# A change to a kernel

A Trainium2 kernel in Tile for eight cores. Each change is traced through the code before it is run; then its result is given, and at the end why.

## The inputs

From the reference program:

~~~python
kernel_name = 'mk_conv_seq_d2_conv_nhwc96_6575f0'
~~~

The reference program's inputs, by name, type and shape, before any split over the cores:

~~~text
x: bfloat16 [4, 128, 96, 96]
L0_conv_g_w: bfloat16 [64, 128]
L0_conv_g_b: bfloat16 [64]
L0_conv_theta_w: bfloat16 [64, 128]
L0_conv_theta_b: bfloat16 [64]
L0_conv_phi_w: bfloat16 [64, 128]
L0_conv_phi_b: bfloat16 [64]
L0_conv_W_w: bfloat16 [128, 64]
L0_conv_W_b: bfloat16 [128]
L0_conv_bn_gamma: bfloat16 [128]
L0_conv_bn_beta: bfloat16 [128]
L0_conv_bn_mean: bfloat16 [128]
L0_conv_bn_var: bfloat16 [128]
L1_conv_g_w: bfloat16 [64, 128]
L1_conv_g_b: bfloat16 [64]
L1_conv_theta_w: bfloat16 [64, 128]
L1_conv_theta_b: bfloat16 [64]
L1_conv_phi_w: bfloat16 [64, 128]
L1_conv_phi_b: bfloat16 [64]
L1_conv_W_w: bfloat16 [128, 64]
L1_conv_W_b: bfloat16 [128]
L1_conv_bn_gamma: bfloat16 [128]
L1_conv_bn_beta: bfloat16 [128]
L1_conv_bn_mean: bfloat16 [128]
L1_conv_bn_var: bfloat16 [128]
~~~

## The kernel

This version passes the check below.

~~~python
import concourse.bass as bass
import concourse.tile as tile
from concourse import mybir
from concourse.libnrt import (
    PhysicalAddress,
    get_dma_mask_from_physical,
    logical_to_physical_core_id,
)
from concourse.masks import make_identity
BF16 = mybir.dt.bfloat16
F32 = mybir.dt.float32
ALU = mybir.AluOpType
AX = mybir.AxisListType
ACTF = mybir.ActivationFunctionType
ENG = mybir.EngineType
C, CI, H, W = 128, 64, 96, 96
HQ = 48 * 96
SHIFT = 32.0
GW = 66
PIECES = [[0, 1, 2], [3, 4], [5, 6, 7, 8]]
PIECE_OF = {t: k for k, ts in enumerate(PIECES) for t in ts}
PIECE_W = [len(t) * (128 + GW) for t in PIECES]
HALF = [0, 1, 0, 1, 0, 1, 0, 1, 0]
CHUNKS = [[(512 * c, 512) for c in range(9)], [(512 * c, 512) for c in range(8)] + [(4096, 256), (4352, 256)]]
SPLIT = [(0, 1), (0, 1, 2)]
LAST = (1, 9)
def part_of(v):
    l, ch, side, t = v
    if ch not in SPLIT[l]:
        return (l, ch, 0)
    return (l, ch, side if l == 0 else int(t >= 5))
def input_shard_spec():
    return {}
def half_of(side, t):
    return 1 if (side == 1 and t == 0) else HALF[t]
def make_groups():
    seq = [(0, 0, 0, 0), (0, 1, 0, 0), (0, 0, 0, 1), (0, 0, 0, 2), (0, 1, 0, 1), (0, 1, 0, 2)]
    def add(l, chs, side, tiles):
        for ch in chs:
            seq.extend((l, ch, side, t) for t in tiles)
    for pr in ((3, 4), (5, 6), (7, 8)):
        add(0, (0, 1), 0, pr)
    add(0, (0, 1), 1, (0, 1, 2))
    for pr in ((3, 4), (5, 6), (7, 8)):
        add(0, (0, 1), 1, pr)
    def full(l, ch):
        add(l, (ch,), 0, range(1, 9))
        seq.extend([(l, ch, 1, 0), (l, ch, 0, 0)])
        add(l, (ch,), 1, range(1, 9))
    for ch in range(2, 9):
        full(0, ch)
    for ch in SPLIT[1]:
        add(1, (ch,), 0, (1, 2, 3, 4))
        seq.extend([(1, ch, 1, 0), (1, ch, 0, 0)])
        add(1, (ch,), 1, (1, 2, 3, 4))
    add(1, SPLIT[1], 0, range(5, 9))
    add(1, SPLIT[1], 1, range(5, 9))
    for ch in range(3, 8):
        full(1, ch)
    groups = [[[seq[0]]]]
    rest = seq[1:]
    groups += [[[v] for v in rest[i:i + 2]] for i in range(0, len(rest), 2)]
    lo, hi = [], []
    for ch in (8, 9):
        lo += [(1, ch, 0, t) for t in (0, 2, 4, 6, 8)] + [(1, ch, 1, t) for t in (2, 4, 6, 8)]
        hi += [(1, ch, 1, t) for t in (0, 1, 3, 5, 7)] + [(1, ch, 0, t) for t in (1, 3, 5, 7)]
    groups += [[lo[j:j + 2], hi[j:j + 2]] for j in range(0, 18, 2)]
    return groups
def kernel(tc, ins, outs):
    nc = tc.nc
    out = outs[0]
    x_in = ins["x"]
    all8 = [list(range(8))]
    with (
        tc.sbuf_pool(name="const", bufs=1) as cp,
        tc.sbuf_pool(name="work", bufs=2) as wp,
        tc.sbuf_pool(name="pp", bufs=16) as pp,
        tc.psum_pool(name="ps_s", bufs=2) as ps_s,
        tc.psum_pool(name="ps_acc", bufs=1) as ps_acc,
        tc.psum_pool(name="ps_m", bufs=2) as ps_m,
    ):
        xs = cp.tile([C, HQ], BF16, name="xs")
        ov = cp.tile([C, 8, HQ + 2], BF16, name="ov")
        ones = cp.tile([128, 1], BF16, name="ones")
        okt = cp.tile([128, 80], F32, name="okt")
        bad = cp.tile([1, 1], mybir.dt.int32, name="bad")
        th = cp.tile([128, HQ], BF16, name="th")
        own = [[cp.tile([128, PIECE_W[k]], BF16, name=f"own{l}_{k}") for k in range(3)] for l in range(2)]
        rcv = [[cp.tile([128, PIECE_W[k]], BF16, name=f"rcv{l}_{k}") for k in range(3)] for l in range(2)]
        rca = [cp.tile([128, 128], BF16, name=f"rca{l}") for l in range(2)]
        phc = [[[cp.tile([128, len(PIECES[k]) * 128], BF16, name=f"phc{l}_{s}_{k}") for k in range(3)] for s in range(2)] for l in range(2)]
        rcps = cp.tile([128, 2, 10, 4], F32, name="rcps")
        negc = cp.tile([128, 1], F32, name="negc")
        warm = cp.tile([128, 1], F32, name="warm")
        ident = cp.tile([128, 128], BF16, name="ident")
        aa = [cp.tile([128, 128], BF16, name=f"aa{l}") for l in range(2)]
        zz = cp.tile([128, 512], BF16, name="zz")
        mhalf = cp.tile([128, 2], F32, name="mhalf")
        veps = cp.tile([128, 2], F32, name="veps")
        rstd = cp.tile([128, 2], F32, name="rstd")
        mean = [cp.tile([128, 1], F32, name=f"mean{l}") for l in range(2)]
        wts = cp.tile([128, 2, 384], BF16, name="wts")
        tbfs = cp.tile([128, 2], F32, name="tbfs")
        wTs = cp.tile([64, 2, 128], BF16, name="wTs")
        beffs = cp.tile([128, 2], F32, name="beffs")
        prm = []
        for l in range(2):
            prm.append({
                "tw": cp.tile([64, 128], BF16, name=f"tw{l}"),
                "pw": cp.tile([64, 128], BF16, name=f"pw{l}"),
                "gw": cp.tile([64, 128], BF16, name=f"gw{l}"),
                "tb": cp.tile([128, 1], BF16, name=f"tb{l}"),
                "ww": cp.tile([128, 64], BF16, name=f"ww{l}"),
                "gb": cp.tile([64, 1], BF16, name=f"gb{l}"),
                "bn": cp.tile([128, 5], BF16, name=f"bn{l}"),
                "wt": wts[:, l, :],
                "tbf": tbfs[:, l:l + 1],
                "inv": cp.tile([128, 1], F32, name=f"inv{l}"),
                "wsc": cp.tile([128, 64], BF16, name=f"wsc{l}"),
                "wT": wTs[:, l, :],
                "dlt": cp.tile([128, 1], F32, name=f"dlt{l}"),
                "beff": beffs[:, l:l + 1],
            })
        def wload(eng, l):
            g = lambda n: ins[f"L{l}_conv_{n}"][:]
            eng.dma_start(out=prm[l]["tw"][:], in_=g("theta_w"))
            eng.dma_start(out=prm[l]["pw"][:], in_=g("phi_w"))
            eng.dma_start(out=prm[l]["gw"][:], in_=g("g_w"))
        def bload(eng, l):
            g = lambda n: ins[f"L{l}_conv_{n}"][:]
            for h in range(2):
                eng.dma_start(out=prm[l]["tb"][h * 64:(h + 1) * 64, :], in_=g("theta_b")[:, None])
        def eload(eng, l):
            g = lambda n: ins[f"L{l}_conv_{n}"][:]
            eng.dma_start(out=prm[l]["ww"][:], in_=g("W_w"))
            eng.dma_start(out=prm[l]["gb"][:], in_=g("g_b")[:, None])
            for j, nm in enumerate(["W_b", "bn_gamma", "bn_beta", "bn_mean", "bn_var"]):
                eng.dma_start(out=prm[l]["bn"][:, j:j + 1], in_=g(nm)[:, None])
        nc.vector.memset(zz[:], 0.0)
        g0 = lambda nm: ins[f"L0_conv_{nm}"][:]
        nc.gpsimd.dma_start(out=prm[0]["tw"][:], in_=g0("theta_w"))
        make_identity(nc, ident[:])
        nc.scalar.dma_start(out=prm[0]["pw"][:], in_=g0("phi_w"))
        nc.scalar.dma_start(out=prm[0]["gw"][:], in_=g0("g_w"))
        with tc.manual_schedule(engines={ENG.SP}):
            for k in range(3):
                for arm in tc.SwitchCoreId([ENG.SP], n=128):
                    r = arm.logical % 8
                    src = x_in[r // 2, :, (r % 2) * 48 + 16 * k:(r % 2) * 48 + 16 * k + 16, :].rearrange("c h w -> c (h w)")
                    nc.sync.dma_start(out=xs[:, k * 1536:(k + 1) * 1536], in_=src)
                if k == 0:
                    bload(nc.sync, 0)
            eload(nc.sync, 0)
            wload(nc.sync, 1)
            bload(nc.sync, 1)
            eload(nc.sync, 1)
        nc.vector.memset(negc[:], -SHIFT)
        nc.vector.memset(rcps[:], 1.0)
        nc.vector.memset(ov[:, :, HQ:HQ + 2], 1.0)
        nc.vector.memset(ones[:], 1.0)
        for l in range(2):
            for k in range(3):
                nc.gpsimd.memset(own[l][k][:, len(PIECES[k]) * 128:], 1.0)
        nc.gpsimd.memset(mhalf[:], -0.5)
        def m_tile(shape, dt, name):
            return ps_m.tile(shape, dt, name=name, tag="m")
        dup = lambda v: v.unsqueeze(1).to_broadcast([128, 2, 64])
        def prep_phi(l):
            d = prm[l]
            pt = m_tile([128, 64], BF16, "pt")
            nc.tensor.transpose(pt[:], d["pw"][:], ident[0:64, 0:64])
            nc.vector.tensor_copy(d["wt"][:, 128:256].rearrange("p (a b) -> p a b", a=2), dup(pt[:]))
            nc.vector.tensor_copy(d["wt"][:, 0:64], d["wt"][:, 128:192])
        def prep_theta(l, pt=None):
            d = prm[l]
            act = pt is not None
            if not act:
                pt = m_tile([128, 64], BF16, "pt")
            nc.tensor.transpose(pt[:], d["tw"][:], ident[0:64, 0:64])
            if act:
                for j in range(2):
                    nc.scalar.activation(d["wt"][:, 256 + 64 * j:320 + 64 * j], pt[:], ACTF.Copy)
            else:
                nc.vector.tensor_copy(d["wt"][:, 256:384].rearrange("p (a b) -> p a b", a=2), dup(pt[:]))
                nc.vector.tensor_copy(d["tbf"][:], d["tb"][:])
        def prep_g(l, pt=None):
            d = prm[l]
            act = pt is not None
            if not act:
                pt = m_tile([128, 64], BF16, "pt")
            nc.tensor.transpose(pt[:], d["gw"][:], ident[0:64, 0:64])
            if act:
                nc.scalar.activation(d["wt"][:, 64:128], pt[:], ACTF.Copy)
            else:
                nc.vector.tensor_copy(d["wt"][:, 64:128], pt[:])
        def prep_bn():
            gp = nc.gpsimd
            for l in range(2):
                gp.tensor_scalar(out=veps[:, l:l + 1], in0=prm[l]["bn"][:, 4:5], scalar1=1.0, scalar2=1e-5, op0=ALU.mult, op1=ALU.add)
            gp.tensor_tensor(out=rstd[:], in0=veps[:], in1=mhalf[:], op=ALU.pow)
            for l in range(2):
                d = prm[l]
                bn = d["bn"]
                gp.tensor_tensor(out=d["inv"][:], in0=rstd[:, l:l + 1], in1=bn[:, 1:2], op=ALU.mult)
                gp.tensor_scalar(out=d["wsc"][:], in0=d["ww"][:], scalar1=d["inv"][:, 0:1], scalar2=1.0, op0=ALU.mult, op1=ALU.mult)
                gp.tensor_tensor(out=d["dlt"][:], in0=bn[:, 0:1], in1=bn[:, 3:4], op=ALU.subtract)
                gp.tensor_tensor(out=d["dlt"][:], in0=d["dlt"][:], in1=d["inv"][:], op=ALU.mult)
                gp.tensor_tensor(out=d["beff"][:], in0=d["dlt"][:], in1=bn[:, 2:3], op=ALU.add)
        def prep_wt(l):
            d = prm[l]
            pw = m_tile([64, 128], BF16, "pw")
            nc.tensor.transpose(pw[:], d["wsc"][:], ident[:])
            nc.vector.tensor_copy(d["wT"][:], pw[:])
        def prep_beff(l):
            d = prm[l]
            pb = m_tile([128, 1], F32, "pb")
            nc.tensor.matmul(pb[:], lhsT=d["wT"][:], rhs=d["gb"][:], start=True, stop=True)
            nc.vector.tensor_add(d["beff"][:], d["beff"][:], pb[:])
        def theta_mm(l, ch, ps):
            nc.tensor.matmul(ps, lhsT=prm[l]["wt"][:, 256:384], rhs=xs[:, ch * 512:(ch + 1) * 512], start=True, stop=True)
        def theta(l, ch):
            pth = m_tile([128, 512], F32, "pth")
            theta_mm(l, ch, pth[:])
            nc.vector.tensor_scalar(out=th[:, ch * 512:(ch + 1) * 512], in0=pth[:], scalar1=prm[l]["tbf"][:, 0:1], scalar2=None, op0=ALU.add)
        def pcol(t):
            k = PIECE_OF[t]
            return k, PIECES[k].index(t)
        def pool2(dst, ps):
            nc.vector.tensor_reduce(
                out=dst.rearrange("p (r j) -> p r j", j=16),
                in_=ps.rearrange("p (r a j b) -> p r j a b", a=2, b=2, j=16),
                axis=AX.XY, op=ALU.max)
        def conv_mm(l, t, ps, w0):
            rb, cg = divmod(t, 3)
            xt = xs[:].rearrange("c (h w) -> c h w", w=W)[:, rb * 16:(rb + 1) * 16, cg * 32:(cg + 1) * 32]
            nc.tensor.matmul(ps, lhsT=prm[l]["wt"][:, w0:w0 + 128], rhs=xt, start=True, stop=True)
        def conv_pool(l, t, ps):
            k, j = pcol(t)
            pool2(own[l][k][:, j * 128:(j + 1) * 128], ps)
        def conv(l, t, ps):
            conv_mm(l, t, ps, HALF[t] * 64)
            conv_pool(l, t, ps)
        def conv_a(l, ps):
            conv_mm(l, 0, ps, 128)
            conv_a_pool(l, ps)
        def conv_a_pool(l, ps):
            pool2(aa[l][:], ps)
            nc.vector.tensor_reduce(out=mean[l][:], in_=aa[l][:], axis=AX.X, op=ALU.add)
            sub(l, phc[l][0][0][0:64, 0:128], aa[l][0:64, :], 0, 64)
        def sub(l, dst, src, p0=0, p1=128):
            nc.vector.tensor_scalar(out=dst, in0=src, scalar1=128.0, scalar2=mean[l][p0:p1, 0:1], op0=ALU.mult, op1=ALU.subtract)
        def center(l, t0, t1):
            k, j0 = pcol(t0)
            _, j1 = pcol(t1)
            sl = slice(j0 * 128, (j1 + 1) * 128)
            sub(l, phc[l][0][k][:, sl], own[l][k][:, sl])
        def g_transpose(l, k, act=False, tag="m"):
            nt = len(PIECES[k])
            pgt = (ps_m if tag == "m" else ps_acc).tile([128, nt, 64], F32, name="pgt", tag=tag)
            for j, t in enumerate(PIECES[k]):
                gs = slice(64 - HALF[t] * 64, 128 - HALF[t] * 64)
                nc.tensor.matmul(pgt[:, j, :], lhsT=own[l][k][:, j * 128:(j + 1) * 128], rhs=ident[:, gs], start=True, stop=True)
            off = nt * 128
            gv = own[l][k][:, off:off + nt * GW].rearrange("p (n e) -> p n e", e=GW)
            if act:
                nc.scalar.activation(gv[:, :, 0:64], pgt[:], ACTF.Copy)
            else:
                nc.vector.tensor_copy(gv[:, :, 0:64], pgt[:])
        def gsl(l, side, t):
            k, j = pcol(t)
            off = len(PIECES[k]) * 128 + j * GW
            return (own if side == 0 else rcv)[l][k][:, off:off + 65]
        def phl(l, side, t):
            k, j = pcol(t)
            h = half_of(side, t)
            return phc[l][side][k][h * 64:(h + 1) * 64, j * 128:(j + 1) * 128]
        shared = [r[:] for rr in rcv for r in rr] + [r[:] for r in rca] + [ov[:]]
        with tc.collective(replica_groups=all8, shared_outs=shared, sems=16) as cc:
            def pair_mask(ps):
                return get_dma_mask_from_physical(ps, ps ^ 1)
            pair_bits = bin(get_dma_mask_from_physical(0, 1)).count("1")
            sent = set()
            def exchange(l, k):
                sent.add((l, k))
                sem = cc.sems[l * 3 + k]
                for arm in tc.SwitchCoreId([ENG.Pool], n=128):
                    ps = arm.pa.phys
                    pa = PhysicalAddress.from_phys(ps ^ 1)
                    kw = dict(remote_sem=sem, pid=pa.pnc, routing_id=pa.rid, dma_engine_mask=pair_mask(ps))
                    cc.remote_dma(rcv[l][k][:], own[l][k][:], **kw)
                    if k == 0:
                        cc.remote_dma(rca[l][64:128, :], own[l][0][0:64, 0:128], **kw)
            def receive(l, k):
                assert (l, k) in sent
                sem = cc.sems[l * 3 + k]
                acq = [rcv[l][k][:]] + ([rca[l][64:128, :]] if k == 0 else [])
                cc.wait_inc(sem, pair_bits * len(acq), acquire=acq)
                nt = len(PIECES[k])
                if k == 0:
                    sub(l, phc[l][1][0][64:128, 0:128], rca[l][64:128, :], 64, 128)
                c0 = 128 if k == 0 else 0
                sub(l, phc[l][1][k][:, c0:nt * 128], rcv[l][k][:, c0:nt * 128])
            def send_out(ch):
                sem = cc.sems[6 + ch]
                q0, qn = CHUNKS[1][ch]
                sl = slice(q0, q0 + qn)
                fl = slice(q0, q0 + qn + (2 if ch == 9 else 0))
                dst = out.rearrange("b c (t h) w -> c b t (h w)", t=2)
                src = ov[:].rearrange("p (b t) q -> p b t q", t=2)
                last = ch == 9
                for arm in tc.SwitchCoreId([ENG.Pool, ENG.SP] + [ENG.Activation] * last, n=256):
                    lg = arm.logical
                    base = lg - lg % 8
                    r = lg % 8
                    nid = arm.node_id_4 & 1
                    phys = [logical_to_physical_core_id(base + q, nid, trn_type="TRN2") for q in range(8)]
                    if r == 0:
                        tot = sum(bin(get_dma_mask_from_physical(phys[q], phys[0])).count("1") for q in range(1, 8))
                        cc.wait_inc(sem, tot, acquire=[ov[:, 1:8, fl]])
                        for t in range(2):
                            eng = nc.scalar if last and t else nc.sync
                            eng.dma_start(out=dst[:, :, t, sl], in_=src[:, :, t, sl])
                    else:
                        pa = PhysicalAddress.from_phys(phys[0])
                        cc.remote_dma(ov[:, r, fl], ov[:, 0, fl], remote_sem=sem, pid=pa.pnc, routing_id=pa.rid,
                                      dma_engine_mask=get_dma_mask_from_physical(phys[r], phys[0]))
            groups = make_groups()
            n = len(groups)
            s_ps, p_sb = {}, {}
            received = set()
            total = {}
            for g in groups:
                for b in g:
                    for v in b:
                        total[part_of(v)] = total.get(part_of(v), 0) + 1
            def early_receive(*key):
                if key not in received:
                    received.add(key)
                    receive(*key)
            def ensure(i):
                if i >= n:
                    return
                for b in groups[i]:
                    for (l, ch, side, t) in b:
                        need = ("theta", l, CHUNKS[l][ch][0] // 512)
                        late = [k for k, v in enumerate(tasks) if v[3] == need]
                        if late:
                            tasks.pop(late[0])[2]()
            def ensure_rx(i):
                for l, ch, side, t in (v for g in groups[i:i + 1] for b in g for v in b):
                    if side == 1:
                        early_receive(l, PIECE_OF[t])
            def width(g):
                return len(g[0]) * CHUNKS[g[0][0][0]][g[0][0][1]][1]
            def qk(i):
                g = groups[i]
                nb = 2
                s = ps_s.tile([128, nb, 512], F32, name=f"s{nb}", tag=f"s{nb}")
                s_ps[i] = s
                cols = max(len(b) for b in g)
                for c in range(cols):
                    for j, b in enumerate(g):
                        if c >= len(b):
                            continue
                        l, ch, side, t = b[c]
                        q0, qn = CHUNKS[l][ch]
                        h = half_of(side, t)
                        nc.tensor.matmul(s[:, j, c * qn:(c + 1) * qn], lhsT=phl(l, side, t),
                                         rhs=th[h * 64:(h + 1) * 64, q0:q0 + qn], start=True, stop=True)
            pvq = []
            def ex(i):
                g = groups[i]
                nb = 2
                w = width(g)
                p = pp.tile([128, nb, 512], BF16, name=f"p{nb}", tag=f"p{nb}")
                s = s_ps.pop(i)
                for j0, j1 in ([(0, 1), (1, 2)] if i == n - 1 else [(0, len(g))]):
                    nc.scalar.activation(p[:, j0:j1, 0:w], s[:, j0:j1, 0:w], ACTF.Exp, bias=-SHIFT, scale=1.0 / 128)
                for j, b in enumerate(g):
                    for c, v in enumerate(b):
                        pvq.append((v, p, j, c))
            accs, done, ys = {}, {}, {}
            tasks = []
            def pv(entry):
                (l, ch, side, t), p, j, c = entry
                q0, qn = CHUNKS[l][ch]
                key = part_of(entry[0])
                if key not in accs:
                    accs[key] = [ps_acc.tile([128, 4, 65], F32, name=f"acc{h}", tag=f"acc{h}") for h in range(1 if (l, ch) == LAST else 2)]
                    done[key] = 0
                acc = accs[key]
                k = done[key]
                done[key] += 1
                g1 = gsl(l, side, t)
                for qt in range(qn // 128):
                    if len(acc) == 1:
                        nc.tensor.matmul(acc[0][:, qt, :], lhsT=p[:, j, c * qn + qt * 128:c * qn + (qt + 1) * 128], rhs=g1,
                                         start=(k == 0 and qt == 0), stop=(done[key] == total[key]), skip_group_check=True)
                        continue
                    for h in range(2):
                        nc.tensor.matmul(acc[h][:, qt, :], lhsT=p[h * 64:(h + 1) * 64, j, c * qn + qt * 128:c * qn + (qt + 1) * 128],
                                         rhs=g1[h * 64:(h + 1) * 64, :],
                                         start=(k == 0 and qt == 0), stop=(done[key] == total[key]),
                                         skip_group_check=True)
                return done[key] == total[key]
            parts = {}
            def norm(key):
                l, ch, seg = key
                a0, a1 = accs[key][0], accs[key][-1]
                nq = CHUNKS[l][ch][1] // 128
                if (l, ch) == LAST:
                    t0 = a0
                elif ch in SPLIT[l] and seg == 0:
                    t0 = wp.tile([128, 4, 65], F32, name="part", tag="part", bufs=3)
                    parts[l, ch] = t0
                else:
                    t0 = wp.tile([128, 4, 65], F32, name="t0", tag="t0")
                if (l, ch) in parts and seg == 1:
                    nc.vector.tensor_add(t0[:], parts[l, ch][:], a0[:])
                elif t0 is not a0:
                    nc.vector.tensor_copy(t0[:, 0:nq, :], a0[:, 0:nq, :])
                if t0 is not a0:
                    nc.vector.tensor_add(t0[:, 0:nq, :], t0[:, 0:nq, :], a1[:, 0:nq, :])
                if ch in SPLIT[l] and seg == 0:
                    return False
                r = rcps[:, l, ch, 0:nq]
                nc.vector.reciprocal(r, t0[:, 0:nq, 64])
                y = wp.tile([128, 4, 64], BF16, name="y", tag="y")
                nc.vector.tensor_mul(y[:, 0:nq, :], t0[:, 0:nq, 0:64], r.unsqueeze(2).to_broadcast([128, nq, 64]))
                ys[(l, ch)] = y
                if (l, ch) == LAST:
                    flag()
                return True
            def flag():
                rv = rcps[:].rearrange("p a b c -> p (a b c)")
                nc.vector.tensor_scalar(out=okt[:], in0=rv, scalar1=1e-30, scalar2=None, op0=ALU.is_ge)
                nc.vector.scalar_tensor_tensor(out=okt[:], in0=rv, scalar=1e30, in1=okt[:], op0=ALU.is_le, op1=ALU.mult)
            def flag2():
                nc.vector.tensor_reduce(out=ov[:, 0, HQ:HQ + 1], in_=okt[:], axis=AX.X, op=ALU.min)
            def transp(l, ch):
                y = ys[(l, ch)]
                nq = CHUNKS[l][ch][1] // 128
                pt = m_tile([64, 4, 128], BF16, "pty")
                for qt in range(nq):
                    nc.tensor.transpose(pt[:, qt, :], y[:, qt, :], ident[:])
                yt = wp.tile([64, 512], BF16, name="yt", tag="yt")
                nc.vector.tensor_copy(yt[:, 0:nq * 128], pt[:, 0:nq, :].rearrange("p a b -> p (a b)"))
                ys[(l, ch)] = yt
                if (l, ch) == LAST:
                    flag2()
            def wconv(l, ch):
                yt = ys.pop((l, ch))
                q0, qn = CHUNKS[l][ch]
                po = m_tile([128, 512], F32, "po")
                nc.tensor.matmul(po[:, 0:qn], lhsT=prm[l]["wT"][:], rhs=yt[:, 0:qn], start=True, stop=True)
                sl = slice(q0, q0 + qn)
                dst = xs[:, sl] if l == 0 else ov[:, 0, sl]
                nc.vector.scalar_tensor_tensor(out=dst, in0=po[:, 0:qn], scalar=prm[l]["beff"][:, 0:1], in1=xs[:, sl], op0=ALU.add, op1=ALU.add)
                if l == 1:
                    send_out(ch)
            def conv_task(t):
                conv(1, t, m_tile([128, 512], F32, "pph")[:])
                if t in (2, 4, 6, 8):
                    center(1, t - 1, t)
            def conv_a_task():
                conv_a(1, m_tile([128, 512], F32, "pph")[:])
            def g_task(k):
                g_transpose(1, k)
                exchange(1, k)
            now = [0]
            def chain(pr, *steps):
                (delay, fn, *key), rest = steps[0], steps[1:]
                def run():
                    fn()
                    if rest:
                        chain(pr, *rest)
                tasks.append((pr, now[0] + delay, run, key[0] if key else None))
            def finish_chunk(key, i):
                now[0] = i
                if not norm(key):
                    return
                l, ch, _ = key
                steps = [(2, lambda: transp(l, ch)), (2, lambda: wconv(l, ch))]
                th_step = (2, lambda: theta(1, ch), ("theta", 1, ch))
                if l == 1:
                    if ch >= 8:
                        steps = [(2, steps[0][1]), (1, steps[1][1])]
                    chain(-1 if ch >= 8 else 0, *steps)
                    return
                chain(-1 if ch == 8 else 0, *steps)
                kv = {2: ["a", 0, 1, 2], 5: [3, 4], 8: [5, 6, 7, 8]}.get(ch)
                if kv:
                    kvs = [(1, conv_a_task if t == "a" else lambda t=t: conv_task(t)) for t in kv] + [(2, lambda: g_task(ch // 3))]
                    if ch < 8:
                        pass
                    kvs[0] = (6, kvs[0][1])
                    chain({2: 0.8, 5: 0.1, 8: -1}[ch], *kvs)
                tasks.append((1, i + 6, th_step[1], th_step[2]))
            def l1_soon(i):
                return n > i + 6 and groups[i + 6][0][0][0] == 1
            def run_tasks(i, cap):
                now[0] = i
                for k in range(cap):
                    ready = [j for j, t in enumerate(tasks) if t[1] <= i]
                    if not ready:
                        return k
                    tasks.pop(min(ready, key=lambda j: (tasks[j][0], j)))[2]()
                return cap
            with tc.manual_schedule(engines={ENG.PE, ENG.Activation, ENG.DVE, ENG.Pool}):
                nc.scalar.activation(warm[:], negc[:], ACTF.Exp, bias=-SHIFT, scale=1.0)
                wz = [ps_s.tile([128, 2, 512], F32, name="s2", tag="s2") for _ in range(2)]
                def warm_up(k):
                    for j in range(k):
                        nc.tensor.matmul(wz[j % 2][:, 0, :], lhsT=zz[:, 0:128], rhs=zz[:], start=True, stop=True)
                warm_up(5)
                prep_phi(0)
                warm_up(2)
                banks = {}
                nka = [0]
                def mm(t, tag):
                    if tag == "m":
                        ps = m_tile([128, 512], F32, "pka")
                    else:
                        ps = ps_acc.tile([128, 512], F32, name=f"k{tag}", tag=tag)
                    banks[t] = ps
                    if t == "a":
                        conv_mm(0, 0, ps[:], 128)
                    else:
                        conv_mm(0, t, ps[:], HALF[t] * 64)
                def pool(t):
                    if t == "a":
                        conv_a_pool(0, banks[t][:])
                    else:
                        conv_pool(0, t, banks[t][:])
                def theta_pe(ch):
                    ps = m_tile([128, 512], F32, "pth")
                    theta_mm(0, ch, ps[:])
                    banks["t", ch] = ps
                def theta_act(ch):
                    nc.scalar.activation(th[:, ch * 512:(ch + 1) * 512], banks["t", ch][:], ACTF.Identity, bias=prm[0]["tb"][:], scale=1.0)
                def filler():
                    ps = m_tile([128, 512], F32, "fill")
                    nc.tensor.matmul(ps[:], lhsT=zz[:, 0:128], rhs=zz[:], start=True, stop=True)
                mm("a", "m")
                prep_theta(0, ps_acc.tile([128, 64], BF16, name="wacc0", tag="acc0"))
                prep_g(0, ps_acc.tile([128, 64], BF16, name="wacc1", tag="acc1"))
                pool("a")
                theta_pe(0)
                mm(1, "acc0")
                mm(2, "acc1")
                mm(3, "m")
                theta_act(0)
                pool(1)
                center(0, 1, 1)
                theta_pe(1)
                theta_act(1)
                qk(0)
                mm(0, "acc0")
                ex(0)
                pool(2)
                center(0, 2, 2)
                qk(1)
                nc.vector.tensor_copy(prm[0]["tbf"][:], prm[0]["tb"][:])
                mm(4, "acc1")
                qk(2)
                pool(0)
                ex(1)
                g_transpose(0, 0, act=True, tag="acc0")
                exchange(0, 0)
                pool(3)
                center(0, 3, 3)
                mm(5, "m")
                qk(3)
                filler()
                mm(6, "acc0")
                pool(4)
                center(0, 4, 4)
                ex(2)
                mm(7, "acc1")
                qk(4)
                pool(5)
                center(0, 5, 5)
                ex(3)
                qk(5)
                pool(6)
                center(0, 6, 6)
                ex(4)
                g_transpose(0, 1, act=True, tag="acc0")
                exchange(0, 1)
                mm(8, "acc0")
                qk(6)
                filler()
                pool(7)
                center(0, 7, 7)
                pool(8)
                center(0, 8, 8)
                ex(5)
                qk(7)
                g_transpose(0, 2)
                exchange(0, 2)
                filler()
                for ch in range(2, 9):
                    tasks.append((0.2 if ch == 2 else 0.7, 6, lambda ch=ch: theta(0, ch), ("theta", 0, ch)))
                now[0] = 6
                chain(0.5, (6, lambda: prep_wt(0)), (2, lambda: prep_beff(0)), (1, lambda: prep_theta(1)), (1, lambda: prep_phi(1)), (1, lambda: prep_g(1)),
                      (1, lambda: prep_wt(1)), (2, lambda: prep_beff(1)))
                fin_step = did = 0
                for i in range(6, n):
                    ex(i)
                    ensure(i + 3)
                    ensure_rx(i + 3)
                    if l1_soon(i):
                        ensure_rx(i + 4)
                        ensure_rx(i + 5)
                        ensure_rx(i + 6)
                    if i < 16:
                        ensure(i + 4)
                        ensure(i + 5)
                        ensure_rx(i + 4)
                        ensure_rx(i + 5)
                    if i + 2 < n:
                        qk(i + 2)
                    due = {("theta", v[0], CHUNKS[v[0]][v[1]][0] // 512) for g in groups[i + 3:i + 8] for b in g for v in b}
                    tasks[:] = [(-0.5, *t[1:]) if t[3] in due else t for t in tasks]
                    ready = [t for t in tasks if t[1] <= i]
                    urgent = any(t[0] < 0 for t in ready)
                    tail = i >= n - 4
                    hold = i == fin_step + 1 and not tail
                    go = bool(ready) and (urgent or hold or not did or (len(ready) > 4 and i % 4 == 0))
                    budget = 0 if hold else 8 * 512 if i >= n - 11 else 512 if did and go else 1024 if go else 2048
                    fin = False
                    cur = None
                    k = 0
                    while budget > 0 and k < len(pvq) and not fin:
                        v = pvq[k][0]
                        if cur is None:
                            open_ = [c for c in accs if done[c] < total[c]]
                            cur = open_[0] if open_ else part_of(v)
                        if part_of(v) != cur:
                            k += 1
                            continue
                        budget -= CHUNKS[v[0]][v[1]][1]
                        fin = pv(pvq.pop(k))
                    if i == 7:
                        prep_bn()
                    if i == n - 1:
                        run_tasks(i + 9, 1)
                    if fin:
                        finish_chunk(cur, i)
                        fin_step = i
                    did = run_tasks(i, 1 if go or tail else 0)
                    if not did and i < n - 12 and (hold or budget >= 1536):
                        filler()
                i = n
                while pvq or tasks:
                    while pvq:
                        v = pvq[0][0]
                        if pv(pvq.pop(0)):
                            finish_chunk(part_of(v), i)
                            break
                    i += 100
                    run_tasks(i, 100)
        pf = m_tile([1, 8], F32, "pf")
        nc.tensor.matmul(pf[:], lhsT=ones[:], rhs=ov[:, :, HQ], start=True, stop=True)
        fs = wp.tile([1, 1], F32, name="fs")
        nc.vector.tensor_reduce(out=fs[:], in_=pf[:], axis=AX.X, op=ALU.add)
        nc.vector.tensor_scalar(out=bad[:], in0=fs[:], scalar1=1023.5, scalar2=None, op0=ALU.is_lt)
        flag_reg = nc.values_load(bad[0:1, 0:1], min_val=0, max_val=1)
        with tc.If(flag_reg > 0, preferred_fallthrough_block=False):
            flat = ov[:].rearrange("p a b -> p (a b)")
            xf = flat[:, 0:9216]
            tf = flat[0:64, 9216:18432]
            kvf = flat[:, 18432:20736]
            gT = flat[:, 20736:21888]
            pr_ = flat[:, 21888:24192]
            pT = flat[:, 24192:26496]
            wl = flat[:, 26496:26880]
            wTl = flat[0:64, 26880:27008]
            tbl = wp.tile([64, 1], F32, name="tbl", bufs=1)
            bel = wp.tile([128, 1], F32, name="bel", bufs=1)
            with tc.For_i(0, 4, 1) as b:
                nc.sync.dma_start(out=xf, in_=x_in[bass.ds(b, 1), :, :, :].rearrange("b c h w -> c (b h w)"))
                with tc.For_i(0, 2, 1) as l:
                    ls = bass.ds(l, 1)
                    nc.vector.tensor_copy(wl, wts[:, ls, :].rearrange("p a b -> p (a b)"))
                    nc.vector.tensor_copy(wTl, wTs[:, ls, :].rearrange("p a b -> p (a b)"))
                    nc.vector.tensor_copy(tbl[:], tbfs[0:64, ls])
                    nc.vector.tensor_copy(bel[:], beffs[:, ls])
                    with tc.For_i(0, 18, 1) as j:
                        ps = m_tile([64, 512], F32, "f1")
                        nc.tensor.matmul(ps[:], lhsT=wl[:, 256:320], rhs=xf[:, bass.ds(j * 512, 512)], start=True, stop=True)
                        nc.vector.tensor_scalar(out=tf[:, bass.ds(j * 512, 512)], in0=ps[:], scalar1=tbl[:, 0:1], scalar2=None, op0=ALU.add)
                    with tc.For_i(0, 24, 1) as j:
                        ps = m_tile([128, 384], F32, "f2")
                        nc.tensor.matmul(ps[:], lhsT=wl[:, 0:128], rhs=xf[:, bass.ds(j * 384, 384)], start=True, stop=True)
                        nc.vector.tensor_reduce(
                            out=kvf[:, bass.ds(j * 96, 96)].rearrange("p (r j) -> p r j", j=48),
                            in_=ps[:].rearrange("p (r a j b) -> p r j a b", a=2, b=2, j=48), axis=AX.XY, op=ALU.max)
                    with tc.For_i(0, 18, 1) as t:
                        ps = m_tile([128, 64], F32, "f3")
                        nc.tensor.matmul(ps[:], lhsT=kvf[:, bass.ds(t * 128, 128)], rhs=ident[:, 64:128], start=True, stop=True)
                        nc.vector.tensor_copy(gT[:, bass.ds(t * 64, 64)], ps[:])
                    with tc.For_i(0, 72, 1) as qi:
                        q = bass.ds(qi * 128, 128)
                        sc = [ps_s.tile([128, 2, 512], F32, name="s2", tag="s2").rearrange("p a b -> p (a b)") for _ in range(2)]
                        sc.append(ps_acc.tile([128, 256], F32, name="acc0", tag="acc0")[:])
                        mx = wp.tile([128, 3], F32, name="mx")
                        nm = wp.tile([128, 1], F32, name="nm")
                        den = wp.tile([128, 3], F32, name="den")
                        dn = wp.tile([128, 1], F32, name="dn")
                        for k in range(5):
                            k0, kn = k * 512, min(512, 2304 - k * 512)
                            nc.tensor.matmul(sc[k // 2][:, k0 % 1024:k0 % 1024 + kn], lhsT=tf[:, q], rhs=kvf[0:64, k0:k0 + kn], start=True, stop=True)
                        for k in range(3):
                            nc.vector.tensor_reduce(out=mx[:, k:k + 1], in_=sc[k], axis=AX.X, op=ALU.max)
                        nc.vector.tensor_reduce(out=nm[:], in_=mx[:], axis=AX.X, op=ALU.max)
                        nc.vector.tensor_scalar(out=nm[:], in0=nm[:], scalar1=-1.0, scalar2=None, op0=ALU.mult)
                        for k in range(3):
                            kn = 256 if k == 2 else 1024
                            nc.scalar.activation(pr_[:, k * 1024:k * 1024 + kn], sc[k], ACTF.Exp, bias=nm[:], scale=1.0, accum_out=den[:, k:k + 1])
                        nc.vector.tensor_reduce(out=dn[:], in_=den[:], axis=AX.X, op=ALU.add)
                        nc.vector.reciprocal(dn[:], dn[:])
                        ya = wp.tile([128, 64], F32, name="ya")
                        nc.vector.memset(ya[:], 0.0)
                        with tc.For_i(0, 3, 1) as t3:
                            pt = m_tile([128, 6, 128], BF16, "f4")
                            for t in range(6):
                                nc.tensor.transpose(pt[:, t, :], pr_[:, bass.ds(t3 * 768 + t * 128, 128)], ident[:])
                            nc.vector.tensor_copy(pT[:, 0:768], pt[:].rearrange("p a b -> p (a b)"))
                            yp = ps_acc.tile([128, 64], F32, name="acc1", tag="acc1")
                            for t in range(6):
                                nc.tensor.matmul(yp[:], lhsT=pT[:, t * 128:(t + 1) * 128], rhs=gT[:, bass.ds(t3 * 384 + t * 64, 64)], start=(t == 0), stop=(t == 5))
                            nc.vector.tensor_add(ya[:], ya[:], yp[:])
                        yb = wp.tile([128, 64], BF16, name="yb")
                        nc.vector.tensor_scalar(out=yb[:], in0=ya[:], scalar1=dn[:, 0:1], scalar2=None, op0=ALU.mult)
                        yT = m_tile([64, 128], BF16, "f5")
                        nc.tensor.transpose(yT[:], yb[:], ident[:])
                        yt = wp.tile([64, 128], BF16, name="ytf")
                        nc.vector.tensor_copy(yt[:], yT[:])
                        po = m_tile([128, 128], F32, "f6")
                        nc.tensor.matmul(po[:], lhsT=wTl, rhs=yt[:], start=True, stop=True)
                        nc.vector.scalar_tensor_tensor(out=xf[:, q], in0=po[:], scalar=bel[:, 0:1], in1=xf[:, q], op0=ALU.add, op1=ALU.add)
                nc.sync.dma_start(out=out[bass.ds(b, 1), :, :, :].rearrange("b c h w -> c (b h w)"), in_=xf)
~~~

## The check

Each version is built for the chip and then run in the instruction-level simulator with its race detector on. The run must end, and the outputs must be finite and agree with the reference within bounds. A version can fail by a data race, a semaphore race, a deadlock, NaN or inf, wrong values, a read of memory that it has not written, or a refusal by the build. The simulator fills memory that was never written with NaN and refuses most reads of bytes that still belong to an earlier tile. Tile gives a tile its slot at its first write; tiles of one tag take their slots in the order in which the code first writes them, while other ready work may be reordered; a deadlock over slots is found when the kernel is built.

## Change 1, to the kernel above

~~~diff
--- before.py
+++ after.py
@@ -1,3 +1,4 @@
+from contextlib import ExitStack
 import concourse.bass as bass
 import concourse.tile as tile
 from concourse import mybir
@@ -33,6 +34,9 @@
     return {}
 def half_of(side, t):
     return 1 if (side == 1 and t == 0) else HALF[t]
+HEAD = 9
+def nbanks(i):
+    return 2 if i < HEAD or i % 2 else 3
 def make_groups():
     seq = [(0, 0, 0, 0), (0, 1, 0, 0), (0, 0, 0, 1), (0, 0, 0, 2), (0, 1, 0, 1), (0, 1, 0, 2)]
     def add(l, chs, side, tiles):
@@ -57,14 +61,18 @@
     add(1, SPLIT[1], 1, range(5, 9))
     for ch in range(3, 8):
         full(1, ch)
-    groups = [[[seq[0]]]]
-    rest = seq[1:]
-    groups += [[[v] for v in rest[i:i + 2]] for i in range(0, len(rest), 2)]
+    banks = [[v] for v in seq]
     lo, hi = [], []
     for ch in (8, 9):
         lo += [(1, ch, 0, t) for t in (0, 2, 4, 6, 8)] + [(1, ch, 1, t) for t in (2, 4, 6, 8)]
         hi += [(1, ch, 1, t) for t in (0, 1, 3, 5, 7)] + [(1, ch, 0, t) for t in (1, 3, 5, 7)]
-    groups += [[lo[j:j + 2], hi[j:j + 2]] for j in range(0, 18, 2)]
+    for j in range(0, 18, 2):
+        banks += [lo[j:j + 2], hi[j:j + 2]]
+    groups = []
+    while banks:
+        k = 1 if not groups else nbanks(len(groups))
+        groups.append(banks[:k])
+        banks = banks[k:]
     return groups
 def kernel(tc, ins, outs):
     nc = tc.nc
@@ -74,11 +82,19 @@
     with (
         tc.sbuf_pool(name="const", bufs=1) as cp,
         tc.sbuf_pool(name="work", bufs=2) as wp,
-        tc.sbuf_pool(name="pp", bufs=16) as pp,
-        tc.psum_pool(name="ps_s", bufs=2) as ps_s,
+        tc.sbuf_pool(name="pp", bufs=8) as pp,
+        tc.psum_pool(name="ps_s", bufs=1) as ps_s,
         tc.psum_pool(name="ps_acc", bufs=1) as ps_acc,
-        tc.psum_pool(name="ps_m", bufs=2) as ps_m,
+        ExitStack() as psum,
     ):
+        head_psum = ExitStack()
+        ps_b = head_psum.enter_context(tc.psum_pool(name="ps_b", bufs=1))
+        ps_m = head_psum.enter_context(tc.psum_pool(name="ps_m", bufs=2))
+        def end_head():
+            nonlocal ps_b, ps_m
+            head_psum.close()
+            ps_b = psum.enter_context(tc.psum_pool(name="ps_3", bufs=1))
+            ps_m = psum.enter_context(tc.psum_pool(name="ps_m1", bufs=1))
         xs = cp.tile([C, HQ], BF16, name="xs")
         ov = cp.tile([C, 8, HQ + 2], BF16, name="ov")
         ones = cp.tile([128, 1], BF16, name="ones")
@@ -346,16 +362,16 @@
                         late = [k for k, v in enumerate(tasks) if v[3] == need]
                         if late:
                             tasks.pop(late[0])[2]()
-            def ensure_rx(i):
+            def ensure_rx(i, must=False):
                 for l, ch, side, t in (v for g in groups[i:i + 1] for b in g for v in b):
-                    if side == 1:
+                    if side == 1 and (must or (l, PIECE_OF[t]) in sent):
                         early_receive(l, PIECE_OF[t])
             def width(g):
                 return len(g[0]) * CHUNKS[g[0][0][0]][g[0][0][1]][1]
             def qk(i):
                 g = groups[i]
-                nb = 2
-                s = ps_s.tile([128, nb, 512], F32, name=f"s{nb}", tag=f"s{nb}")
+                nb = nbanks(i)
+                s = (ps_s if i % 2 else ps_b).tile([128, nb, 512], F32, name=f"s{nb}", tag=f"s{nb}")
                 s_ps[i] = s
                 cols = max(len(b) for b in g)
                 for c in range(cols):
@@ -370,9 +386,9 @@
             pvq = []
             def ex(i):
                 g = groups[i]
-                nb = 2
+                nb = nbanks(i)
                 w = width(g)
-                p = pp.tile([128, nb, 512], BF16, name=f"p{nb}", tag=f"p{nb}")
+                p = pp.tile([128, nb, 512], BF16, name=f"p{nb}", tag=f"p{nb}", bufs=8 if nb == 3 else 15)
                 s = s_ps.pop(i)
                 for j0, j1 in ([(0, 1), (1, 2)] if i == n - 1 else [(0, len(g))]):
                     nc.scalar.activation(p[:, j0:j1, 0:w], s[:, j0:j1, 0:w], ACTF.Exp, bias=-SHIFT, scale=1.0 / 128)
@@ -508,7 +524,7 @@
                 return cap
             with tc.manual_schedule(engines={ENG.PE, ENG.Activation, ENG.DVE, ENG.Pool}):
                 nc.scalar.activation(warm[:], negc[:], ACTF.Exp, bias=-SHIFT, scale=1.0)
-                wz = [ps_s.tile([128, 2, 512], F32, name="s2", tag="s2") for _ in range(2)]
+                wz = [p.tile([128, 2, 512], F32, name="s2", tag="s2") for p in (ps_b, ps_s)]
                 def warm_up(k):
                     for j in range(k):
                         nc.tensor.matmul(wz[j % 2][:, 0, :], lhsT=zz[:, 0:128], rhs=zz[:], start=True, stop=True)
@@ -607,8 +623,10 @@
                 fin_step = did = 0
                 for i in range(6, n):
                     ex(i)
+                    if i == HEAD - 1:
+                        end_head()
                     ensure(i + 3)
-                    ensure_rx(i + 3)
+                    ensure_rx(i + 3, True)
                     if l1_soon(i):
                         ensure_rx(i + 4)
                         ensure_rx(i + 5)
@@ -626,8 +644,8 @@
                     urgent = any(t[0] < 0 for t in ready)
                     tail = i >= n - 4
                     hold = i == fin_step + 1 and not tail
-                    go = bool(ready) and (urgent or hold or not did or (len(ready) > 4 and i % 4 == 0))
-                    budget = 0 if hold else 8 * 512 if i >= n - 11 else 512 if did and go else 1024 if go else 2048
+                    go = bool(ready) and (urgent or hold or not did or did < 2 or len(ready) > 3)
+                    budget = 0 if hold else 8 * 512 if i >= n - 9 else (2048 if i % 2 else 1024) if go else (3072 if i % 2 else 2048)
                     fin = False
                     cur = None
                     k = 0
@@ -648,8 +666,9 @@
                     if fin:
                         finish_chunk(cur, i)
                         fin_step = i
-                    did = run_tasks(i, 1 if go or tail else 0)
-                    if not did and i < n - 12 and (hold or budget >= 1536):
+                    ran = run_tasks(i, 1 if go or tail else 0)
+                    did = did + 1 if ran else 0
+                    if not ran and i < HEAD - 1 and (hold or budget >= 1536):
                         filler()
                 i = n
                 while pvq or tasks:
@@ -702,22 +721,21 @@
                         nc.vector.tensor_copy(gT[:, bass.ds(t * 64, 64)], ps[:])
                     with tc.For_i(0, 72, 1) as qi:
                         q = bass.ds(qi * 128, 128)
-                        sc = [ps_s.tile([128, 2, 512], F32, name="s2", tag="s2").rearrange("p a b -> p (a b)") for _ in range(2)]
-                        sc.append(ps_acc.tile([128, 256], F32, name="acc0", tag="acc0")[:])
-                        mx = wp.tile([128, 3], F32, name="mx")
+                        sc = [p.tile([128, k, 512], F32, name=f"s{k}", tag=f"s{k}").rearrange("p a b -> p (a b)") for p, k in ((ps_b, 3), (ps_s, 2))]
+                        sc[1] = sc[1][:, 0:768]
+                        mx = wp.tile([128, 2], F32, name="mx")
                         nm = wp.tile([128, 1], F32, name="nm")
-                        den = wp.tile([128, 3], F32, name="den")
+                        den = wp.tile([128, 2], F32, name="den")
                         dn = wp.tile([128, 1], F32, name="dn")
                         for k in range(5):
                             k0, kn = k * 512, min(512, 2304 - k * 512)
-                            nc.tensor.matmul(sc[k // 2][:, k0 % 1024:k0 % 1024 + kn], lhsT=tf[:, q], rhs=kvf[0:64, k0:k0 + kn], start=True, stop=True)
-                        for k in range(3):
+                            nc.tensor.matmul(sc[k // 3][:, k0 % 1536:k0 % 1536 + kn], lhsT=tf[:, q], rhs=kvf[0:64, k0:k0 + kn], start=True, stop=True)
+                        for k in range(2):
                             nc.vector.tensor_reduce(out=mx[:, k:k + 1], in_=sc[k], axis=AX.X, op=ALU.max)
                         nc.vector.tensor_reduce(out=nm[:], in_=mx[:], axis=AX.X, op=ALU.max)
                         nc.vector.tensor_scalar(out=nm[:], in0=nm[:], scalar1=-1.0, scalar2=None, op0=ALU.mult)
-                        for k in range(3):
-                            kn = 256 if k == 2 else 1024
-                            nc.scalar.activation(pr_[:, k * 1024:k * 1024 + kn], sc[k], ACTF.Exp, bias=nm[:], scale=1.0, accum_out=den[:, k:k + 1])
+                        for k in range(2):
+                            nc.scalar.activation(pr_[:, k * 1536:min(k * 1536 + 1536, 2304)], sc[k], ACTF.Exp, bias=nm[:], scale=1.0, accum_out=den[:, k:k + 1])
                         nc.vector.tensor_reduce(out=dn[:], in_=den[:], axis=AX.X, op=ALU.add)
                         nc.vector.reciprocal(dn[:], dn[:])
                         ya = wp.tile([128, 64], F32, name="ya")
~~~

### Trace

1. Hunks in order.
- `HEAD`, `nbanks`: after group 0, group i has 2 banks if i < 9 or i is odd, otherwise 3.
- `make_groups`: the bank list is cut by `nbanks`.
- Pools: `ps_s` goes to one buffer. `ps_b`/`ps_m` are replaced in `end_head` by `ps_3`/`ps_m1`.
- `ensure_rx`: receives only pieces in `sent`, unless `must`.
- `qk`/`ex`: tags s2/s3 and p2/p3; p3 has 8 buffers, p2 has 15.
- Warm-up tiles come from both pools. `end_head()` runs at i = 8.
- `go`, `budget`, `did` and the filler condition change.
- Fallback: two score tiles, 1536 and 768 columns.

2. PSUM banks. Head: `ps_s` 2, `ps_b` 2, acc0 and acc1 2, `ps_m` 2, total 8. After the swap: 2 + 3 + 2 + 1 = 8. `head_psum` closes its pools last-in first-out, and `psum` was entered after `ps_acc`, so nesting holds.

3. Does a score tile outlive its pool? `qk(8)` is in `ps_b` and `ex(8)` reads it just before `end_head`. `qk(9)`, written at i = 7, is odd and sits in `ps_s`. `qk(10)` at i = 8 comes after the swap and is the first s3 tile. `m_tile` looks up `ps_m` at call time through `nonlocal`. Every m tile is used up inside one function or before the loop. Tile orders reuse of the addresses. Closed.

4. One m buffer: does any function need two? `transp` holds `pty`, `wconv` holds `po`, `g_transpose` holds `pgt`; each is copied out before the next allocation. The fallback uses f1 to f6 one at a time. Closed.

5. Group shapes. `seq` has 9·18 + 8·18 = 306 banks, plus 18 paired ones: 324. Groups 0 to 8 take 17, leaving 307 = 61·5 + 2. So n = 132, and group 131 is odd with 2 banks, which matches `[(0, 1), (1, 2)]`. No 3-bank group is partial, and `ex` reads only written banks. Width is 512 everywhere, as paired banks are 2·256. Each lo or hi bank still holds one row half, so no bank receives two row tiles together.

6. SBUF. p2 is 15·2048 = 30720 and p3 8·3072 = 24576: 55296 against 32768. The constants come to about 123 KB (`ov` 73760) and `work` to about 10 KB, near 189 KB in total, under the Trainium skill's usable 208 KiB by far more than 5 KiB.

7. Could `ex` starve for a p slot, with `qk(i+2)` blocking PE ahead of the freeing `pv`? In the head, entries of chunk 1 stay while (0,0,0) is served: i = 6, 7, 8, 9 pop 2, 4, 2, 1. At `ex(11)` the p2 tiles held are groups 1 to 9 and 11, ten of 15. Part (0,1,0) ends at i = 13. Later backlog falls, as step 8 counts. Closed for slots.

8. Sharper question: layer-1 tiles 5 to 8 have no `ensure`. `qk` reads `phc[1][0][2]`, written only by `conv_task` after chunk 8 of layer 0 finishes at some F8. Its chain gives conv 5 at F8+6, 6 at +7, 7 at +8, 8 at +9, `g_task(2)` at +11. Layer 0 ends at bank 161, in group 66. Bank 192, the first t = 5, is group 79, with `qk` at i = 77. Group 80 (banks 194 to 196) holds t = 7, 8, with `qk` at i = 78. So conv 8 must run by i = 77: F8 ≤ 68, while F8 ≥ 66. The budget must be walked.

9. Walk, cumulative pops. Part (0,0,1) ends at i = 17 (27) and (0,1,1) at 21 (36). Then i = 23 four (four tasks ready), 24 no-go four, 25 four, 26 two, 27 four: chunk 2 ends at 27 (54). Hold at 28, then 4, 4, 4, 2, 4: chunk 3 ends at 33 (72). Likewise chunk 4 at 39 (90). From 41: 4, 2, 4, 4, 4, chunk 5 at 45 (108). By then P(45) = 109 banks exist, so popping is bound by production. From 47: 114, 116, 119, 122, 124, and chunk 6 ends at 52 (126). From 54: 130, 134, 136, 139, 141, chunk 7 at 59 (144).

10. Chunk 8: hold at 60; i = 61 pops to 149, 62 to 151, 63 to 154, 64 to 157, 65 to 159. At i = 66 theta(1,7) is ready, `did` is 1, go holds on an even step, two pops: 161 of 162. At i = 67 nothing is ready, so the budget is 3072 and the last entry pops: F8 = 67. That meets F8 ≤ 68 by one iteration.

11. Follow-on. Priority -1 makes every ready step urgent: transp 69, wconv 71, conv 5 to 8 at 73 to 76, exchange (1,2) at 78. `qk(79)` at 77 needs centre 6 (written at 74); `qk(80)` at 78 needs centre 8 (written at 76). Convs 6 to 8 read `xs` chunks finished at 71. Closed.

12. Receives. Side-1 t ≥ 5 begins at bank 204, group 84; the `must` call is at i = 81, after 78, so `assert (l, k) in sent` holds. Exchanges (1,0) and (1,1) ran at about 42 and 56, before the first `must` calls for layer 1 near i = 64 to 66. Guarded calls merely skip, and every group from 9 on meets its `must` call one iteration before its `qk`. Each key is still received once with the same count, so semaphores are unchanged.

13. Tail. Chunks 8 and 9 of layer 1 share only the paired banks 314 and 315, in group 128. From i = 123 the budget outside a hold is 8·512, sixteen 256-wide entries, and `cur` keeps chunk 9 behind chunk 8; backlog is only a few groups, so the FIFO drain after the loop does not meet an interleaved pair.

14. Fallback build: k = 0 to 2 go to `sc[0]` at 0, 512, 1024; k = 3, 4 to `sc[1]` at 0 and 512 with 512 and 256 columns, each in one bank. `pr_` splits at 1536 and ends at 2304. Legal.

15. Weighing: no space, slot or semaphore fault appears. The riskiest access is `qk(80)` reading `phc[1][0][2]`, closed by `center(1, t - 1, t)` at i = 76, with a margin of one iteration in a hand count. The forecast is a pass, with the remaining doubt on that count and on the backlog of layer 1.

Verdict before the run: it passes the check (chance of passing: 82 in 100).

### Result

The version passed the check.

## Why change 1 passed

A near version deadlocked:

~~~text
concourse.bass_interp.DeadlockException: Deadlock detected!
Tile p2_1376 (needed by I-1377, InstActivation from kernel.py::394) is waiting for a slot of tag 'p2' (without tag= or offset=, a tile's tag is its name) of pool 'pp' (bufs=8); all of that tag's slots are held by p2_1115, p2_1257, p2_1286, p2_1341, p2_676, p2_953, p2_962, p2_969.
Tile s2_1378 (needed by I-1379, InstMatmult from kernel.py::384) is waiting for a slot of tag 's2' (without tag= or offset=, a tile's tag is its name) of pool 'ps_s' (bufs=1); all of that tag's slots are held by s2_1290.
If the tiles on a line above must be live at the same time, raise bufs= for their tag or give some of them another tag.
[cut]
~~~

From that version to this one:

~~~diff
--- before.py
+++ after.py
@@ -389,5 +389,5 @@
                 nb = nbanks(i)
                 w = width(g)
-                p = pp.tile([128, nb, 512], BF16, name=f"p{nb}", tag=f"p{nb}")
+                p = pp.tile([128, nb, 512], BF16, name=f"p{nb}", tag=f"p{nb}", bufs=8 if nb == 3 else 15)
                 s = s_ps.pop(i)
                 for j0, j1 in ([(0, 1), (1, 2)] if i == n - 1 else [(0, len(g))]):
~~~

The easiest place to break is the slots of tag `p2` in the head. `cur = open_[0] if open_ else part_of(v)` serves part (0,0,0) first, so the chunk 1 entries stay in `pvq`. Groups 1 to 8 each hold one such entry (banks 1, 4, 5, 8, 9, 12, 13, 16). By the code's count, `ex(9)` therefore meets eight held tiles, and no PV for chunk 1 is written before i = 11.

The near version gave `p2` the pool's `bufs=8`. Its message lists eight held `p2` tiles, with p2_1376 waiting, and s2_1378 waiting on s2_1290. These are likely groups 1 to 8, the tile of `ex(9)`, and the score tiles of `qk(11)` and `qk(9)`; the message names no group. The cycle follows. `ex(9)` waits for a slot that only chunk 1's PV matmuls free. On PE they stand behind `qk(11)`, which needs the single `ps_s` buffer that `ex(9)` must read first.

Here `bufs=8 if nb == 3 else 15` gives 15 slots. The count peaks at ten, at `ex(11)` (groups 1 to 9 and 11). The old kernel had `bufs=16`. That a tile keeps its slot until its last access is Tile's release rule; the message only lists which tiles hold the slots. Nothing was built from the near version, so nothing reached a chip.

The trace in hindsight. The forecast was right. Step 7 decided it: it asked whether `ex` could starve while `qk(i+2)` blocks PE, and its pops 2, 4, 2, 1 and "ten of 15" recount correctly. Its pointer "as step 8 counts" is false: step 8 counts deadlines, and the later pops are in steps 9 and 10. Its "Later backlog falls" holds for the held `p` tiles only (eleven after `ex(11)`, eight after `ex(23)`): by the pops of step 9 the unread banks first rise, from 15 after `ex(11)` to 18 after `ex(23)`. Recounted and agreeing: n = 132, group 79 for bank 192, group 84 for bank 204, F8 ≤ 68, and the pops of step 9 through chunk 3. The walk for chunks 4 to 8 was checked against the banks produced, not for every `go`. The pass settles the doubts on `qk(80)` and the layer 1 backlog for the simulator only.

To carry over. When a tag is split or its pool's `bufs` is lowered, count the tiles still holding unread entries at each first write, including entries that a serve-one-part-first rule leaves waiting, and check whether the freeing matmuls sit behind one that needs the blocked engine.
